# Transformer layer: half-step routed FFN, causal rotary attention, half-step routed FFN

A Trainium2 kernel in raw Bass, and a series of changes to it. Each change is traced through the code, then its result is given.

`build_tables` splits the weights into float16 high and low parts and makes the constant tables, then `ffn_phase`, `attention_phase` and a second `ffn_phase` run with DRAM tensors between them. In the attention phase every engine walks the same `schedule` of slots, each slot being one sample and one group of four heads, with later stages of a group lagging by one to three slots. The tensor engine fills three `mx_ps` banks in the order `MX_BANK`, and the vector engine reduces them in `maxima` to the row maxima `mx`. These are transposed, negated into `mneg` and written by DMA into rows 48 and 112 of `q_stack`, so that the second score matmul already carries the shift before `ACT.Exp`. Semaphores such as `mx_done` and `max_done`, with thresholds computed from the slot number `G`, order the engines.

## The inputs

The reference program's inputs, by name, type and shape:

~~~text
L0_attn_x: float32 [32, 512, 256]
L0_attn_Wqkv: float32 [768, 256]
L0_attn_Wo: float32 [256, 256]
L0_ffn_Wr: float32 [256, 8]
L0_ffn_br: float32 [8]
L0_ffn_W1: float32 [8, 256, 256]
L0_ffn_b1: float32 [8, 256]
L0_ffn_W2: float32 [8, 256, 256]
L0_ffn_b2: float32 [8, 256]
~~~

## The kernel

This version passes the check below. Parts that the changes do not touch are left out, as marked.

~~~python
from contextlib import ExitStack
import concourse.bass as bass
from concourse import mybir
ALU = mybir.AluOpType
ACT = mybir.ActivationFunctionType
AX_X = mybir.AxisListType.X
F32 = mybir.dt.float32
F16 = mybir.dt.float16
BF16 = mybir.dt.bfloat16
I32 = mybir.dt.int32
U32 = mybir.dt.uint32
P = 128
B, T, D = 32, 512, 256
E, TOP_K = 8, 2
NT = T // P
NC = D // P
EPS = 1e-5
H = 16
DH = D // H
GH = 4
MX_BANK = (0, 1, 0, 1, 2, 0, 1, 2, 0, 1, 2)
TURN_BANK = 2
FIRST_SLOT = -6
HALF = 0.5
class At:
    def __init__(self, k, c):
        self.k, self.c = k, c
    def __add__(self, n):
        return At(self.k, self.c + n)
    @property
    def par(self):
        return self.c % 2
    @property
    def half(self):
        return self.k + self.c // 2
    @property
    def b(self):
        return self.k * 2 + self.c
def wait(eng, sem, value):
    if isinstance(value, int) and value <= 0:
        return
    eng.wait_ge(sem, value)
def hold(sp, issue, sem, value):
    if isinstance(value, int) and value <= 0:
        return
    sp.wait_ge(sem, value)
    sp.sem_inc(issue, 1)
# ... lines 48 to 50 left out
    def __init__(self, hi, lo):
        self.hi, self.lo = hi, lo
TERMS = (("hi", "hi"), ("lo", "hi"), ("hi", "lo"))
def over_samples(eng, step):
    step(At(0, 0), first=True, last=False)
    step(At(0, 1), first=False, last=False)
    with eng.Fori(0, (B - 4) // 2) as k:
        step(At(k, 2), first=False, last=False)
        step(At(k, 3), first=False, last=False)
    step(At(0, B - 2), first=False, last=False)
    step(At(0, B - 1), first=False, last=True)
def layernorm_stats(nc, dve, stats_step, stats_done, b, x, stats, pair, ve):
    for t in range(NT):
# ... lines 64 to 67 left out
    nc.vector.tensor_tensor(pair[:, 1, :], stats[:, :, 1], stats[:, :, 4], ALU.subtract)
    nc.vector.tensor_tensor(pair[:, 2, :], stats[:, :, 2], stats[:, :, 5], ALU.add).then_inc(stats_step, 1)
    dve.wait_ge(stats_step, 3 * b + 2)
    nc.vector.tensor_scalar(ve[:, 1, :], pair[:, 0, :], -0.5, None, ALU.mult)
    nc.vector.tensor_tensor(pair[:, 3, :], pair[:, 1, :], pair[:, 1, :], ALU.mult)
    nc.vector.tensor_scalar(pair[:, 4, :], pair[:, 2, :], 1.0 / D, EPS, ALU.mult, ALU.add).then_inc(stats_step, 1)
    dve.wait_ge(stats_step, 3 * b + 3)
    nc.vector.scalar_tensor_tensor(out=ve[:, 0, :], in0=pair[:, 3, :], scalar=0.25, in1=pair[:, 4, :],
                                   op0=ALU.mult, op1=ALU.add).then_inc(stats_done, 1)
def build_tables(nc, tab, W1, W2, b1T, WqkvT, WoT):
    with ExitStack() as ctx:
        sb = lambda n, s, d: ctx.enter_context(nc.sbuf_tensor(n, s, d))
        sem = lambda n: ctx.enter_context(nc.semaphore(n))
        w1f = sb("w1_stage", [P, E, NC * D], F32)
        w2f = sb("w2_stage", [P, E, NC * D], F32)
        qkvf = sb("qkv_stage", [P, NC, 3 * D], F32)
        wof = sb("wo_stage", [P, NC, D], F32)
        loaded = {n: sem(f"{n}_loaded") for n in ("w1", "w2", "b1", "qkv", "wo")}
        ident_zeroed = sem("ident_zeroed")
        w1_hi, w2_hi, small_hi, tables_done = sem("w1_hi"), sem("w2_hi"), sem("small_hi"), sem("tables_done")
        block = ctx.enter_context(nc.Block())
        @block.sync
        def _(sp):
            sp.dma_start(w1f[:].rearrange("p e (c n) -> p e c n", c=NC),
                         W1.rearrange("e (c p) n -> p e c n", p=P)).then_inc(loaded["w1"], 16)
            sp.dma_start(w2f[:].rearrange("p e (c n) -> p e c n", c=NC),
                         W2.rearrange("e (c p) n -> p e c n", p=P)).then_inc(loaded["w2"], 16)
            sp.dma_start(tab.b1[:], b1T).then_inc(loaded["b1"], 16)
            sp.wait_ge(loaded["b1"], 16)
        @block.scalar
        def _(act):
            act.dma_start(qkvf[:], WqkvT.rearrange("(c p) n -> p c n", p=P)).then_inc(loaded["qkv"], 16)
            act.dma_start(wof[:], WoT.rearrange("(c p) n -> p c n", p=P)).then_inc(loaded["wo"], 16)
            act.wait_ge(loaded["w1"], 16)
            nc.scalar.activation(tab.w1.hi[:], w1f[:], ACT.Copy).then_inc(w1_hi, 1)
            act.wait_ge(loaded["qkv"], 16)
            nc.scalar.activation(tab.qkv.hi[:], qkvf[:], ACT.Copy).then_inc(small_hi, 1)
            act.wait_ge(loaded["wo"], 16)
            nc.scalar.activation(tab.wo.hi[:], wof[:], ACT.Copy).then_inc(small_hi, 1)
        @block.vector
        def _(dve):
            dve.wait_ge(loaded["w2"], 16)
            nc.vector.tensor_copy(tab.w2.hi[:], w2f[:]).then_inc(w2_hi, 1)
            dve.wait_ge(w1_hi, 1)
            nc.vector.tensor_tensor(tab.w1.lo[:], w1f[:], tab.w1.hi[:], ALU.subtract).then_inc(tables_done, 1)
            dve.wait_ge(w2_hi, 1)
            nc.vector.tensor_tensor(tab.w2.lo[:], w2f[:], tab.w2.hi[:], ALU.subtract).then_inc(tables_done, 1)
            dve.wait_ge(small_hi, 2)
            nc.vector.tensor_tensor(tab.qkv.lo[:], qkvf[:], tab.qkv.hi[:], ALU.subtract).then_inc(tables_done, 1)
            nc.vector.tensor_tensor(tab.wo.lo[:], wof[:], tab.wo.hi[:], ALU.subtract).then_inc(tables_done, 1)
            dve.wait_ge(tables_done, 8)
        @block.gpsimd
        def _(pool):
            nc.gpsimd.memset(tab.ident[:], 0.0).then_inc(ident_zeroed, 1)
            nc.gpsimd.memset(tab.minus_half[:], -0.5).then_inc(tables_done, 1)
            nc.gpsimd.memset(tab.quarter[:], HALF / TOP_K).then_inc(tables_done, 1)
            nc.gpsimd.memset(tab.identb[:], 0.0).then_inc(ident_zeroed, 1)
            nc.gpsimd.memset(tab.mask[:], 0.0).then_inc(ident_zeroed, 1)
            pool.wait_ge(ident_zeroed, 3)
            nc.gpsimd.affine_select(out=tab.ident[:], in_=tab.ident[:], compare_op=ALU.not_equal, fill=1.0,
                                    base=0, pattern=[[-1, P]], channel_multiplier=1).then_inc(tables_done, 1)
            nc.gpsimd.affine_select(out=tab.identb[:], in_=tab.identb[:], compare_op=ALU.not_equal, fill=1.0,
                                    base=0, pattern=[[-1, P]], channel_multiplier=1).then_inc(ident_zeroed, 1)
            nc.gpsimd.affine_select(out=tab.mask[:], in_=tab.mask[:], compare_op=ALU.is_ge, fill=-1e30,
                                    base=0, pattern=[[-1, P]], channel_multiplier=1).then_inc(tables_done, 1)
            pool.wait_ge(ident_zeroed, 4)
def ffn_phase(nc, tag, tab, src, dst, Wr, br, b2):
    with ExitStack() as ctx:
        sb = lambda n, s, d: ctx.enter_context(nc.sbuf_tensor(f"{tag}_{n}", s, d))
        pb = lambda n, s, d: ctx.enter_context(nc.psum_tensor(f"{tag}_{n}", s, d))
        sem = lambda n: ctx.enter_context(nc.semaphore(f"{tag}_{n}"))
        row = sb("row", [B, D], F32)
        row_n = sb("row_n", [B, D], F32)
        row_stats = sb("row_stats", [B, 6], F32)
        row_mv = sb("row_mv", [B, 2], F32)
        row_ve = sb("row_ve", [B, 2], F32)
        row_rstd = sb("row_rstd", [B, 1], F32)
        rowT = sb("rowT", [P, NC, B], F32)
        wr = sb("wr", [P, NC, E], F32)
        brb = sb("brb", [B, E], F32)
        logits = sb("logits", [B, E], F32)
# ... lines 149 to 186 left out
        def load_x(sp, s):
            hold(sp, issue, xn_done, NT * s.b - NT)
            hold(sp, issue, res_ready, s.b - 1)
            sp.dma_start(x[s.par][:].rearrange("p t d -> p (t d)"),
                         src_v[bass.ds(s.b, 1)].rearrange("b p n -> p (b n)")).then_inc(x_loaded[s.par], 16)
        def route(sp, s, k):
            return sp.value_load(routes[0:1, bass.ds(s.b * TOP_K + k, 1)], min_val=0, max_val=E - 1)
# ... lines 194 to 215 left out
            def load_second(s, e):
                hold(sp, issue, y_done, 2 * s.b - 2)
                for k in range(TOP_K):
                    sp.dma_start(w2[s.par].hi[:, k, :], tab.w2.hi[:, bass.ds(e[k], 1), :]).then_inc(w2_loaded[s.par], 16)
                    sp.dma_start(w2[s.par].lo[:, k, :], tab.w2.lo[:, bass.ds(e[k], 1), :]).then_inc(w2_loaded[s.par], 16)
# ... lines 221 to 228 left out
            def store(s):
                hold(sp, issue, out_done, 2 * s.b + 2)
                sp.dma_start(dst_v[bass.ds(s.b, 1)].rearrange("b p n -> p (b n)"),
                             res[s.par][:].rearrange("p t d -> p (t d)")).then_inc(stored[s.par], 16)
# ... lines 233 to 242 left out
        @block.gpsimd
        def _(pool):
            pool.wait_ge(r_stats, 4)
            nc.gpsimd.tensor_tensor(row_rstd[:], row_ve[:, 0:1], tab.minus_half[0:B, 0:1], ALU.pow).then_inc(r_rstd, 1)
            pool.wait_ge(r_rstd, 1)
            nc.gpsimd.tensor_scalar(row_n[:], row[:], row_ve[:, 1:2], row_rstd[:, 0:1], ALU.add, ALU.mult).then_inc(r_norm, 1)
            def norm(s):
                pool.wait_ge(stats_done, s.b + 1)
                nc.gpsimd.tensor_tensor(rstd[:], ve[:, 0, :], tab.minus_half[:, 0:NT], ALU.pow).then_inc(rstd_done, 1)
                wait(pool, xT_done, NC * s.b)
                pool.wait_ge(rstd_done, s.b + 1)
                pool.sem_inc(norm_starts, 1)
                for t in range(NT):
                    nc.gpsimd.tensor_scalar(xn[:, t, :], x[s.par][:, t, :], ve[:, 1, t:t + 1], rstd[:, t:t + 1],
                                            ALU.add, ALU.mult).then_inc(xn_done, 1)
            def residual(s):
                pool.wait_ge(b2_loaded[s.par], 16 * TOP_K * (s.half + 1))
                pool.wait_ge(x_loaded[s.par], 16 * (s.half + 1))
                wait(pool, stored[s.par], 16 * s.half)
                nc.gpsimd.tensor_tensor(b2sum[:], b2s[s.par][:, 0, :], b2s[s.par][:, 1, :], ALU.add).then_inc(b2_step, 1)
                pool.wait_ge(b2_step, 2 * s.b + 1)
                nc.gpsimd.tensor_tensor(b2q[:], b2sum[:], tab.quarter[:], ALU.mult).then_inc(b2_step, 1)
                pool.wait_ge(b2_step, 2 * s.b + 2)
                nc.gpsimd.tensor_tensor(res[s.par][:], x[s.par][:],
                                        b2q[:].rearrange("p (t d) -> p t d", t=1).broadcast_to([P, NT, D]),
                                        ALU.add).then_inc(res_ready, 1)
            norm(At(0, 0))
            def step(s, first, last):
                if not last:
                    norm(s + 1)
                residual(s)
            over_samples(pool, step)
        @block.vector
        def _(dve):
# ... lines 277 to 280 left out
            dve.wait_ge(r_stats, 2)
            nc.vector.tensor_scalar(row_ve[:, 0:1], row_mv[:, 1:2], EPS, None, ALU.add).then_inc(r_stats, 1)
            nc.vector.tensor_scalar(row_ve[:, 1:2], row_mv[:, 0:1], -1.0, None, ALU.mult).then_inc(r_stats, 1)
            dve.wait_ge(r_T, 1)
            nc.vector.tensor_copy(rowT[:].rearrange("p c b -> p (c b)"), xT_ps[0][:, 0:NC * B]).then_inc(r_Tcopied, 1)
            dve.wait_ge(r_logits, 1)
            dve.wait_ge(wr_loaded, 32)
            nc.vector.tensor_tensor(logits[:], xT_ps[1][0:B, 0:E], brb[:], ALU.add).then_inc(r_Tcopied, 1)
            dve.wait_ge(r_Tcopied, 2)
            nc.vector.max(top[:], logits[:]).then_inc(r_top, 1)
            dve.wait_ge(r_top, 1)
            nc.vector.max_index(top_i[:], top[:], logits[:]).then_inc(r_top, 1)
            def norm_stats(s):
                dve.wait_ge(x_loaded[s.par], 16 * (s.half + 1))
                wait(dve, xn_done, NT * s.b)
                layernorm_stats(nc, dve, stats_step, stats_done, s.b, x[s.par], stats, pair, ve)
# ... lines 297 to 316 left out
            def output(s):
                dve.wait_ge(res_ready, s.b + 1)
                for g in range(2):
                    dve.wait_ge(y_done, 2 * s.b + g + 1)
                    r = res[s.par][:, 2 * g:2 * g + 2, :]
                    nc.vector.scalar_tensor_tensor(out=r, in0=y_ps[g][:], scalar=HALF / TOP_K, in1=r,
                                                   op0=ALU.mult, op1=ALU.add).then_inc(out_done, 1)
            over_samples(dve, step)
            output(At(0, B - 1))
# ... lines 326 to 401 left out
def attention_phase(nc, tab, src, dst, cos, sin):
    with ExitStack() as ctx:
        sb = lambda n, s, d: ctx.enter_context(nc.sbuf_tensor(f"at_{n}", s, d))
        pb = lambda n, s, d: ctx.enter_context(nc.psum_tensor(f"at_{n}", s, d))
        sem = lambda n: ctx.enter_context(nc.semaphore(f"at_{n}"))
# ... lines 407 to 412 left out
        pair = sb("pair", [P, 5, NT], F32)
        ve = sb("ve", [P, 2, NT], F32)
        rstd = sb("rstd", [P, NT], F32)
        xT = Split(sb("xThi", [P, NC, T], F16), sb("xTlo", [P, NC, T], F16))
        swapped = [sb(f"swapped{i}", [P, T], F32) for i in range(2)]
        by_cos = [sb(f"by_cos{i}", [P, T], F32) for i in range(2)]
        by_sin = [sb(f"by_sin{i}", [P, T], F32) for i in range(2)]
        rotated = [sb(f"rotated{i}", [P, T], F32) for i in range(2)]
        qk = Split(sb("qk_hi", [P, 4, T], F16), sb("qk_lo", [P, 4, T], F16))
        q_stack = [sb(f"q_stack{i}", [P, H, T], F16) for i in range(2)]
        k_stack = [sb(f"k_stack{i}", [P, H // 2, T], F16) for i in range(2)]
        v = [sb(f"v{i}", [P, NT, H, 2 * DH], F32) for i in range(2)]
        mx = [sb(f"mx{i}", [P, GH, NT], F32) for i in range(2)]
        mneg = [sb(f"mneg{i}", [NT * GH, P], F16) for i in range(2)]
        probs = sb("probs", [P, 10, T], F32)
        o32 = sb("o32", [P, T], F32)
        inverse = sb("inverse", [P, NT * GH], F32)
        on = [sb(f"on{i}", [P, NT, D], F32) for i in range(2)]
        oT = Split(sb("oT_hi", [P, NC, T], F16), sb("oT_lo", [P, NC, T], F16))
        res = [sb(f"res{i}", [P, NT, D], F32) for i in range(2)]
        st_ps = [pb(f"st_ps{i}", [P, T], F32) for i in range(2)]
        mx_ps = [pb(f"mx_ps{i}", [P, T], F32) for i in range(3)]
        pv_ps = pb("pv_ps", [P, T], F32)
        x_ps = [pb(f"x_ps{i}", [P, T], F32) for i in range(2)]
        image = nc.dram_tensor("qk_image", (4, D, T), F16, kind="Internal").ap()
        tables_loaded, stacks_zeroed, stacks_set, consts_set = sem("tables_loaded"), sem("stacks_zeroed"), sem("stacks_set"), sem("consts_set")
        x_loaded, q_written, k_written, q_stacked = sem("x_loaded"), sem("q_written"), sem("k_written"), sem("q_stacked")
        k_stacked, stats_step, stats_done, rstd_done = sem("k_stacked"), sem("stats_step"), sem("stats_done"), sem("rstd_done")
        xn_starts, xn_done, xT_done, xT_hi = sem("xn_starts"), sem("xn_done"), sem("xT_done"), sem("xT_hi")
        xT_lo, qk_done, rope_in, sin_done = sem("xT_lo"), sem("qk_done"), sem("rope_in"), sem("sin_done")
        rope_done, qk_hi, qk_lo, v_done = sem("rope_done"), sem("qk_hi"), sem("qk_lo"), sem("v_done")
        v_copied, mx_done, max_done, mt_done = sem("v_copied"), sem("mx_done"), sem("max_done"), sem("mt_done")
        mt_copied, st_done, exp_done, masked = sem("mt_copied"), sem("st_done"), sem("exp_done"), sem("masked")
        pv_done, o_copied, o_turned, inverse_done = sem("pv_done"), sem("o_copied"), sem("o_turned"), sem("inverse_done")
        on_done, oT_done, oT_hi, oT_lo = sem("on_done"), sem("oT_done"), sem("oT_hi"), sem("oT_lo")
        o_done, res_done, issue, mask_starts = sem("o_done"), sem("res_done"), sem("issue"), sem("mask_starts")
        res_loaded = [sem(f"res_loaded{i}") for i in range(2)]
        stored = [sem(f"stored{i}") for i in range(2)]
        rows_set = [sem(f"rows_set{i}") for i in range(2)]
        block = ctx.enter_context(nc.Block())
        src_v = src.rearrange("b (t p) d -> b p t d", p=P)
        dst_v = dst.rearrange("b (t p) d -> b p t d", p=P)
        def schedule(eng, slot):
            for g in (2, 3):
                slot(At(0, -2), g)
            for c in range(-1, 3):
                for g in range(4):
                    slot(At(0, c), g)
            with eng.Fori(0, (B - 6) // 2) as k:
                for c in (3, 4):
                    for g in range(4):
                        slot(At(k, c), g)
            for c in range(B - 3, B + 1):
                for g in range(4):
                    slot(At(0, c), g)
            slot(At(0, B + 1), 0)
        def group(G):
            return not isinstance(G, int) or 0 <= G < B * 4
        def sample(s):
            return not isinstance(s.b, int) or 0 <= s.b < B
        def of_group(s, g, lag):
            return s + (g - lag) // 4, (g - lag) % 4
        @block.sync
        def _(sp):
            sp.dma_start(cos_t[:], cos).then_inc(tables_loaded, 16)
            sp.dma_start(sin_t[:], sin).then_inc(tables_loaded, 16)
            def read_stack(stack, heads, part, rows):
                for par in range(2):
                    for at, lo in enumerate(rows):
                        img = image[2 * part + lo].rearrange("(j a r) n -> a r j n", a=2, r=DH)[par]
                        sp.dma_start(stack[64 * par + DH * at:64 * par + DH * at + DH, heads(par), :], img).then_inc(
                            k_stacked if part else q_stacked, 16)
            def slot(s, g):
                G = 4 * s.b + g
                if isinstance(G, int) and G == FIRST_SLOT + 1:
                    sp.wait_ge(stacks_zeroed, 6)
                    for i in range(2):
                        for par in range(2):
                            sp.dma_start(k_stack[i][64 * par + 48:64 * par + 49, :, :], ones[:]).then_inc(stacks_set, 16)
                    sp.wait_ge(stacks_set, 64)
                if group(G - 1):
                    ps, pg = of_group(s, g, 1)
                    hold(sp, issue, mt_copied, G)
                    for a in range(GH):
                        row = q_stack[ps.par][64 * (a % 2) + 48:64 * (a % 2) + 49, GH * pg + a, :]
                        sp.dma_start(row.rearrange("p (i n) -> p i n", i=NT), mneg[(g - 1) % 2][NT * a:NT * (a + 1), :]).then_inc(rows_set[(g - 1) % 2], 16)
                if g == 0 and sample(s + -2):
                    n = s + -2
                    hold(sp, issue, res_done, 2 * n.b + 2)
                    sp.dma_start(dst_v[bass.ds(n.b, 1)].rearrange("b p t d -> p (b t) d"),
                                 res[n.par][:]).then_inc(stored[n.par], 16)
                if g == 0 and sample(s + -1):
                    n = s + -1
                    hold(sp, issue, stored[n.par], 16 * n.half)
                    sp.dma_start(res[n.par][:],
                                 src_v[bass.ds(n.b, 1)].rearrange("b p t d -> p (b t) d")).then_inc(res_loaded[n.par], 16)
                if g == (1 if not isinstance(s.b, int) or s.b > -2 else 2) and sample(s + 2):
                    n = s + 2
                    hold(sp, issue, xn_done, NT * n.b)
                    sp.dma_start(x[:], src_v[bass.ds(n.b, 1)].rearrange("b p t d -> p (b t) d")).then_inc(x_loaded, 16)
                if g == 1 and sample(s + 1):
                    n = s + 1
                    hold(sp, issue, qk_lo, 4 * n.b + 2)
                    for part, t in ((0, qk.hi), (1, qk.lo)):
                        sp.dma_start(image[part].rearrange("(c p) n -> p c n", p=P), t[:, 0:2, :]).then_inc(q_written, 16)
                if g == 2 and sample(s + 1):
                    n = s + 1
                    hold(sp, issue, st_done, 40 * (n.b - 1))
                    hold(sp, issue, q_written, 32 * (n.b + 1))
                    read_stack(q_stack[n.par], lambda par: slice(par, H, 2), 0, (0, 0, 1))
                    for par in range(2):
                        sp.dma_start(q_stack[n.par][64 * par + 48:64 * par + 49, par::2, :], zeros[:]).then_inc(q_stacked, 16)
                    hold(sp, issue, qk_lo, 4 * n.b + 4)
                    for part, t in ((2, qk.hi), (3, qk.lo)):
                        sp.dma_start(image[part].rearrange("(c p) n -> p c n", p=P), t[:, 2:4, :]).then_inc(k_written, 16)
                if g == 3 and sample(s + 1):
                    n = s + 1
                    hold(sp, issue, k_written, 32 * (n.b + 1))
                    read_stack(k_stack[n.par], lambda par: slice(0, H // 2), 1, (0, 1, 0))
                    hold(sp, issue, k_stacked, 96 * (n.b + 1))
                    hold(sp, issue, q_stacked, 128 * (n.b + 1))
# ... lines 534 to 537 left out
        def _(pool):
            nc.gpsimd.memset(ones[:], 1.0).then_inc(stacks_zeroed, 1)
            nc.gpsimd.memset(zeros[:], 0.0).then_inc(stacks_zeroed, 1)
            def mask(G, at, ap, dims):
                pool.sem_inc(mask_starts, 1)
                nc.gpsimd.affine_select(out=ap, in_=ap, compare_op=ALU.is_ge, fill=0.0, base=0,
                                        pattern=[[0, d] for d in dims] + [[1, P]], channel_multiplier=-1).then_inc(masked, 1)
            def rope(n, t):
                idx = 4 * n.b + t
                pool.wait_ge(rope_in, idx + 1)
                nc.gpsimd.tensor_tensor(by_sin[t % 2][:], swapped[t % 2][:], sin_t[:], ALU.mult).then_inc(sin_done, 1)
                wait(pool, qk_lo, idx - 1)
                pool.wait_ge(sin_done, idx + 1)
                nc.gpsimd.tensor_tensor(rotated[t % 2][:], by_cos[t % 2][:], by_sin[t % 2][:], ALU.add).then_inc(rope_done, 1)
            pool.wait_ge(tables_loaded, 32)
            def slot(s, g):
                G = 4 * s.b + g
                if group(G - 2):
                    pool.wait_ge(exp_done, 10 * (G - 2) + 4)
                    mask(G, 0, probs[:, 0:4, 0:P], (4,))
                if g < 2 and sample(s + 1):
                    rope(s + 1, 2 * g)
                if g == 2 and sample(s + 2):
                    n = s + 2
                    pool.wait_ge(stats_done, n.b + 1)
                    nc.gpsimd.tensor_tensor(rstd[:], ve[:, 0, :], tab.minus_half[:, 0:NT], ALU.pow).then_inc(rstd_done, 1)
                    wait(pool, xT_done, NC * n.b)
                    pool.wait_ge(rstd_done, n.b + 1)
                    pool.sem_inc(xn_starts, 1)
                    for t in range(NT):
                        nc.gpsimd.tensor_scalar(xn[:, t, :], x[:, t, :], ve[:, 1, t:t + 1], rstd[:, t:t + 1],
                                                ALU.add, ALU.mult).then_inc(xn_done, 1)
                if group(G - 2):
                    pool.wait_ge(exp_done, 10 * (G - 2) + 8)
                    mask(G, 1, probs[:, 4:8, 0:P], (4,))
                    mask(G, 2, probs[:, 4:8, 3 * P:4 * P], (4,))
                    pool.wait_ge(exp_done, 10 * (G - 2) + 10)
                    mask(G, 3, probs[:, 8:10, :].rearrange("p c (a n) -> p (c a) n", a=2)[:, :, 0:P], (4,))
                if g < 2 and sample(s + 1):
                    rope(s + 1, 2 * g + 1)
            schedule(pool, slot)
        @block.vector
        def _(dve):
            for i in range(2):
                nc.vector.memset(v[i][:], 1.0).then_inc(consts_set, 1)
            def begin_rope(n, t):
                idx = 4 * n.b + t
                dve.wait_ge(qk_done, idx + 1)
                wait(dve, rope_done, idx - 1)
                nc.vector.tensor_tensor(by_cos[t % 2][:], x_ps[t % 2][:], cos_t[:], ALU.mult)
                nc.vector.stream_shuffle(swapped[t % 2][:], x_ps[t % 2][:], [i ^ 1 for i in range(32)]).then_inc(rope_in, 1)
            def rope_low(n, t):
                dve.wait_ge(qk_hi, 4 * n.b + t + 1)
                wait(dve, q_written if t < 2 else k_written, 32 * n.b)
                nc.vector.tensor_tensor(qk.lo[:, t, :], rotated[t % 2][:], qk.hi[:, t, :], ALU.subtract).then_inc(qk_lo, 1)
            def maxima(s, g, n):
                G = 4 * s.b + g
                dve.wait_ge(mx_done, 11 * G + n + 1)
                if n == 0:
                    wait(dve, mt_done, G - 1)
                bank = mx_ps[MX_BANK[n]]
                out = mx[g % 2]
                if n < 4:
                    o_ap, i_ap = out[:, n, 3:4], bank[:]
                elif n < 8:
                    o_ap, i_ap = out[:, n - 4, 2:3], bank[:, 0:3 * P]
                elif n < 10:
                    a = 2 * (n - 8)
                    o_ap, i_ap = out[:, a:a + 2, 1], bank[:].rearrange("p (a n) -> p a n", a=2)
                else:
                    o_ap, i_ap = out[:, :, 0], bank[:].rearrange("p (a n) -> p a n", a=4)
                nc.vector.tensor_reduce(o_ap, i_ap, AX_X, ALU.max).then_inc(max_done, 1)
            dve.wait_ge(tables_loaded, 32)
            dve.wait_ge(consts_set, 2)
            def normalise_output(s, g):
                G = 4 * s.b + g
                os, og = of_group(s, g, 3)
                turned = pv_ps[:].rearrange("p (i a d) -> p i a d", i=NT, a=GH)
                dve.wait_ge(o_turned, G - 2)
                nc.vector.reciprocal(inverse[:].rearrange("p (i a) -> p i a", i=NT), turned[:, :, :, DH]).then_inc(inverse_done, 1)
                wait(dve, oT_done, NC * (os.b - 1))
                dve.wait_ge(inverse_done, G - 2)
                for i in range(NT):
                    ins = nc.vector.tensor_tensor(
                        on[os.par][:, i, GH * DH * og:GH * DH * (og + 1)].rearrange("p (a d) -> p a d", a=GH),
                        turned[:, i, :, 0:DH],
                        inverse[:, GH * i:GH * i + GH].rearrange("p (a d) -> p a d", d=1).broadcast_to([P, GH, DH]), ALU.mult)
                ins.then_inc(on_done, 1)
            def low_of(lo, hi, n, c, hi_done, lo_done):
                dve.wait_ge(hi_done, NC * n.b + c + 1)
                nc.vector.tensor_tensor(lo[:, c, :], x_ps[c][:], hi[:, c, :], ALU.subtract).then_inc(lo_done, 1)
            def slot(s, g):
                G = 4 * s.b + g
                for n in range(11):
                    if group(G):
                        maxima(s, g, n)
                    if g in (1, 2) and sample(s + 1) and n in (0, 3):
                        rope_low(s + 1, 2 * (g - 1) + (n == 3))
                    if group(G - 3) and n == 5:
                        normalise_output(s, g)
                    if g < 2 and sample(s + 1) and n in (2, 6):
                        begin_rope(s + 1, 2 * g + (n == 6))
                    if g == 2 and sample(s + 2) and n == 1:
                        dve.wait_ge(x_loaded, 16 * ((s + 2).b + 1))
                        wait(dve, xn_done, NT * (s + 2).b)
                        layernorm_stats(nc, dve, stats_step, stats_done, (s + 2).b, x, stats, pair, ve)
                    if isinstance(G, int) and G == FIRST_SLOT and n == 2:
                        for i in range(2):
                            nc.vector.memset(q_stack[i][:], 0.0).then_inc(stacks_zeroed, 1)
                            nc.vector.memset(k_stack[i][:], 0.0).then_inc(stacks_zeroed, 1)
                    if g == 3 and sample(s + 2) and n in (1, 2):
                        low_of(xT.lo, xT.hi, s + 2, n - 1, xT_hi, xT_lo)
                    if g == 3 and sample(s + -1) and n in (5, 7):
                        low_of(oT.lo, oT.hi, s + -1, int(n == 7), oT_hi, oT_lo)
                    if g == 3 and sample(s + -1) and n == 10:
                        add_residual(s + -1, 0)
                    if g == 0 and sample(s + -2) and n == 0:
                        add_residual(s + -2, 1)
            def add_residual(n, j):
                dve.wait_ge(res_loaded[n.par], 16 * (n.half + 1))
                dve.wait_ge(o_done, 2 * n.b + j + 1)
                r = res[n.par][:, 2 * j:2 * j + 2, :]
                nc.vector.tensor_tensor(r, x_ps[j][:].rearrange("p (t d) -> p t d", t=2), r, ALU.add).then_inc(res_done, 1)
            schedule(dve, slot)
        @block.scalar
        def _(act):
            def exps(G, cs):
                for c in cs:
                    wait(act, pv_done, 4 * (G - 3) + (1 if c < 4 else 3 if c < 8 else 4))
                    act.wait_ge(st_done, 10 * (G - 2) + c + 1)
                    nc.scalar.activation(probs[:, c, :], st_ps[c % 2][:], ACT.Exp, scale=DH ** -0.5).then_inc(exp_done, 1)
            def rope_high(n, t):
                act.wait_ge(rope_done, 4 * n.b + t + 1)
                wait(act, q_written if t < 2 else k_written, 32 * n.b)
                nc.scalar.activation(qk.hi[:, t, :], rotated[t % 2][:], ACT.Copy).then_inc(qk_hi, 1)
            act.wait_ge(consts_set, 2)
            def high_of(hi, n, c, ps_done, hi_done):
                act.wait_ge(ps_done, NC * n.b + c + 1)
                nc.scalar.activation(hi[:, c, :], x_ps[c][:], ACT.Copy).then_inc(hi_done, 1)
            def slot(s, g):
                G = 4 * s.b + g
                for n in range(10):
                    if group(G - 2):
                        exps(G, [n])
                    if g in (1, 2) and sample(s + 1) and n in (0, 2):
                        rope_high(s + 1, 2 * (g - 1) + (n == 2))
                    if group(G - 1) and n == 1:
                        act.wait_ge(mt_done, G)
                        wait(act, rows_set[(g - 3) % 2], 64 * (2 * s.b + (g - 3) // 2 + 1))
                        nc.scalar.activation(mneg[(g - 1) % 2][:], mx_ps[TURN_BANK][0:NT * GH, 0:P], ACT.Copy, scale=-1.0).then_inc(mt_copied, 1)
                    if group(G - 3) and n == 3:
                        act.wait_ge(pv_done, 4 * (G - 2))
                        wait(act, o_turned, G - 3)
                        nc.scalar.activation(o32[:], pv_ps[:], ACT.Copy).then_inc(o_copied, 1)
                    if g == 3 and sample(s + 2) and n in (0, 1):
                        wait(act, v_done, 2 * (s + 2).b)
                        high_of(xT.hi, s + 2, n, xT_done, xT_hi)
                    if g == 2 and sample(s + 1) and n in (4, 7):
                        v_copy(s + 1, int(n == 7))
                    if g == 3 and sample(s + -1) and n in (4, 5):
                        wait(act, o_done, 2 * (s + -1).b)
                        high_of(oT.hi, s + -1, n - 4, oT_done, oT_hi)
            def v_copy(n, j):
# ... lines 701 to 705 left out
                ins.then_inc(v_copied, 1)
            schedule(act, slot)
        @block.tensor
        def _(pe):
            def part(t, p):
                return t.hi if p == "hi" else t.lo
            def turn_maxima(s, g):
                G = 4 * s.b + g
                pe.wait_ge(max_done, 11 * G)
                nc.tensor.transpose(mx_ps[TURN_BANK][0:NT * GH, 0:P], mx[(g - 1) % 2][:].rearrange("p a i -> p (a i)"),
                                    tab.ident[:]).then_inc(mt_done, 1)
            def max_scores(s, g, n):
                G = 4 * s.b + g
                if n == 4:
                    wait(pe, mt_copied, G)
                else:
                    wait(pe, max_done, 11 * G + (-2, -1, 1, 2, None, 3, 4, 5, 6, 7, 8)[n])
                if n == 0:
                    pe.wait_ge(q_stacked, 128 * (s.b + 1))
                    pe.wait_ge(k_stacked, 96 * (s.b + 1))
                bank = mx_ps[MX_BANK[n]]
                i, heads = (3, [n]) if n < 4 else (2, [n - 4]) if n < 8 else (1, [2 * n - 16, 2 * n - 15]) if n < 10 else (0, range(4))
                w = (i + 1) * P
                for at, a in enumerate(heads):
                    h = GH * g + a
                    nc.tensor.matmul(bank[:, at * w:at * w + w], q_stack[s.par][:, h, i * P:(i + 1) * P],
                                     k_stack[s.par][:, h // 2, 0:w], start=True, stop=False)
                    ins = nc.tensor.matmul(bank[:, at * w + i * P:at * w + w], tab.identb[:], tab.mask[:], start=False, stop=True)
                ins.then_inc(mx_done, 1)
            def scores(s, g, c):
                G = 4 * s.b + g - 2
                ss, sg = of_group(s, g, 2)
                bank = st_ps[c % 2]
                wait(pe, exp_done, 10 * G + c - 1)
                if c == 0:
                    pe.wait_ge(rows_set[g % 2], 64 * (2 * s.b + (g - 2) // 2 + 1))
                h = GH * sg + (c % 4 if c < 8 else 2 * (c - 8))
                work = [(h, 0, 0, 0)] if c < 4 else [(h, 1, P, 0), (h, 3, 3 * P, 3 * P)] if c < 8 else \
                    [(h, 2, 2 * P, 0), (h + 1, 2, 2 * P, 2 * P)]
                for hh, kt, q0, col in work:
                    ins = nc.tensor.matmul(bank[:, col:col + T - q0], k_stack[ss.par][:, hh // 2, kt * P:(kt + 1) * P],
                                           q_stack[ss.par][:, hh, q0:T], start=True, stop=True)
                ins.then_inc(st_done, 1)
            def probs_v(s, g, lag, nth, kt):
                G = 4 * s.b + g - lag
# ... lines 751 to 755 left out
                pe.wait_ge(masked, 4 * G + nth + 1)
                for a in range(GH):
                    p = (probs[:, a, :], probs[:, 4 + a, 0:3 * P], probs[:, 8 + a // 2, (a % 2) * 2 * P:(a % 2) * 2 * P + 2 * P],
                         probs[:, 4 + a, 3 * P:])[kt]
                    ins = nc.tensor.matmul(pv_ps[32 * a:32 * a + 32, kt * P:T], v[ss.par][:, kt, GH * sg + a, :], p,
                                           start=(kt == 0), stop=(nth == 3), tile_position=(0, 32 * a))
                ins.then_inc(pv_done, 1)
            def project_qk(n, t, half):
# ... lines 764 to 768 left out
                if t >= 2 and not half:
                    pe.wait_ge(rope_in, idx - 1)
                for i, (wp, xp) in enumerate(TERMS):
                    ins = nc.tensor.matmul(x_ps[t % 2][:], part(tab.qkv, wp)[:, int(half), t * P:(t + 1) * P],
                                           part(xT, xp)[:, int(half), :], start=(i == 0 and not half), stop=(i == 2 and half))
# ... lines 774 to 793 left out
            def turn_output(s, g):
                G = 4 * s.b + g
# ... lines 796 to 821 left out
            def slot(s, g):
                G = 4 * s.b + g
                cur, run = group(G), group(G - 2)
                if isinstance(G, int) and G == 0:
                    pe.wait_ge(stacks_set, 64)
                before = group(G - 3)
                for n in range(11):
                    if run and n < 10:
                        scores(s, g, n)
                    if cur:
                        max_scores(s, g, n)
                    if n == 2 and before:
                        probs_v(s, g, 3, 1, 1)
                    if n == 1 and group(G - 1):
                        turn_maxima(s, g)
                    if n == 2 and before:
                        probs_v(s, g, 3, 2, 3)
                        probs_v(s, g, 3, 3, 2)
                    if n == 5 and before:
                        turn_output(s, g)
                    if g < 2 and sample(s + 1) and n in (0, 1, 4, 5):
                        project_qk(s + 1, 2 * g + (n > 3), half=(n in (1, 5)))
                    if g == 2 and sample(s + 1) and n in (0, 1, 4, 5):
                        project_v(s + 1, (0, 1, 4, 5).index(n))
                    if g == 3 and sample(s + 2) and n == 0:
                        transposes(s + 2)
                    if run and n == 8:
                        probs_v(s, g, 2, 0, 0)
                    if g == 3 and sample(s + -1) and n == 4:
                        transpose_o(s + -1, s)
                    if g == 3 and sample(s + -1) and n >= 9:
                        project_o(s + -1, 2 * (n - 9))
                        project_o(s + -1, 2 * (n - 9) + 1)
            schedule(pe, slot)
def program(nc, x, WqkvT, WoT, Wr, br, W1, b1T, W2, b2, cos, sin, out):
    with ExitStack() as ctx:
        sb = lambda n, s, d: ctx.enter_context(nc.sbuf_tensor(n, s, d))
        tab = Tables()
        tab.w1 = Split(sb("w1_hi", [P, E, NC * D], F16), sb("w1_lo", [P, E, NC * D], F16))
        tab.w2 = Split(sb("w2_hi", [P, E, NC * D], F16), sb("w2_lo", [P, E, NC * D], F16))
        tab.b1 = sb("b1_table", [P, E, NC], F32)
        tab.qkv = Split(sb("qkv_hi", [P, NC, 3 * D], F16), sb("qkv_lo", [P, NC, 3 * D], F16))
        tab.wo = Split(sb("wo_hi", [P, NC, D], F16), sb("wo_lo", [P, NC, D], F16))
        tab.ident = sb("ident", [P, P], F32)
        tab.identb = sb("identb", [P, P], BF16)
        tab.mask = sb("mask", [P, P], BF16)
        tab.quarter = sb("quarter", [P, D], F32)
        tab.minus_half = sb("minus_half", [P, NT], F32)
        build_tables(nc, tab, W1, W2, b1T, WqkvT, WoT)
        x1 = nc.dram_tensor("after_ffn1", (B, T, D), F32, kind="Internal").ap()
        x2 = nc.dram_tensor("after_attention", (B, T, D), F32, kind="Internal").ap()
        ffn_phase(nc, "f1", tab, x, x1, Wr, br, b2)
        attention_phase(nc, tab, x1, x2, cos, sin)
        ffn_phase(nc, "f2", tab, x2, out, Wr, br, b2)
_OUT = ((B, T, D), "float32")
def kernel(L0_attn_x, L0_attn_Wqkv, L0_attn_Wo, L0_ffn_Wr, L0_ffn_br, L0_ffn_W1, L0_ffn_b1, L0_ffn_W2, L0_ffn_b2):
    import numpy as np
    import concourse.bacc as bacc
    from concourse.bass_utils import run_bass_kernel_spmd
    freqs = np.exp(np.float32(-np.log(10000.0)) * np.arange(0, DH, 2, dtype=np.float32) / np.float32(DH)).astype(np.float32)
    angles = np.arange(T, dtype=np.float32)[None, :] * freqs[(np.arange(P) % DH) // 2][:, None]
# ... lines 883 to 895 left out
    }
    nc = bacc.Bacc("TRN2", target_bir_lowering=False, num_devices=1)
    arrays, args = {}, []
    for name, a in ins.items():
        a = np.ascontiguousarray(a)
        arrays[f"in_{name}"] = a
        args.append(nc.dram_tensor(f"in_{name}", a.shape, mybir.dt.from_np(a.dtype), kind="ExternalInput").ap())
    args.append(nc.dram_tensor("out_0", _OUT[0], mybir.dt.from_np(np.dtype(_OUT[1])), kind="ExternalOutput").ap())
# ... lines 904 to 907 left out
~~~

## The check

Each version is built for the chip and then run in the instruction-level simulator with its race detector on. The run must end, and the outputs must be finite and agree with the reference within bounds. A version can fail by a data race (a PSUM bank conflict among them), a semaphore race, a deadlock, NaN or inf, wrong values, a read of memory that it has not written, or a refusal by the build. The simulator fills memory that was never written with NaN and refuses most reads of bytes that still belong to an earlier tile.

## Change 1, to the kernel above

This one passes the check and is taken as given; a later change starts from it.

~~~diff
--- before.py
+++ after.py
@@ -22,6 +22,7 @@
 TURN_BANK = 2
 FIRST_SLOT = -6
 HALF = 0.5
+LOWEST = -3.0e38
 class At:
     def __init__(self, k, c):
         self.k, self.c = k, c
@@ -728,9 +729,8 @@
                 w = (i + 1) * P
                 for at, a in enumerate(heads):
                     h = GH * g + a
-                    nc.tensor.matmul(bank[:, at * w:at * w + w], q_stack[s.par][:, h, i * P:(i + 1) * P],
-                                     k_stack[s.par][:, h // 2, 0:w], start=True, stop=False)
-                    ins = nc.tensor.matmul(bank[:, at * w + i * P:at * w + w], tab.identb[:], tab.mask[:], start=False, stop=True)
+                    ins = nc.tensor.matmul(bank[:, at * w:at * w + w], q_stack[s.par][:, h, i * P:(i + 1) * P],
+                                           k_stack[s.par][:, h // 2, 0:w], start=True, stop=True)
                 ins.then_inc(mx_done, 1)
             def scores(s, g, c):
                 G = 4 * s.b + g - 2
~~~

## Change 2, on top of change 1

~~~diff
--- before.py
+++ after.py
@@ -22,7 +22,6 @@
 TURN_BANK = 2
 FIRST_SLOT = -6
 HALF = 0.5
-LOWEST = -3.0e38
 class At:
     def __init__(self, k, c):
         self.k, self.c = k, c
@@ -122,16 +121,12 @@
             nc.gpsimd.memset(tab.ident[:], 0.0).then_inc(ident_zeroed, 1)
             nc.gpsimd.memset(tab.minus_half[:], -0.5).then_inc(tables_done, 1)
             nc.gpsimd.memset(tab.quarter[:], HALF / TOP_K).then_inc(tables_done, 1)
-            nc.gpsimd.memset(tab.identb[:], 0.0).then_inc(ident_zeroed, 1)
             nc.gpsimd.memset(tab.mask[:], 0.0).then_inc(ident_zeroed, 1)
-            pool.wait_ge(ident_zeroed, 3)
+            pool.wait_ge(ident_zeroed, 2)
             nc.gpsimd.affine_select(out=tab.ident[:], in_=tab.ident[:], compare_op=ALU.not_equal, fill=1.0,
                                     base=0, pattern=[[-1, P]], channel_multiplier=1).then_inc(tables_done, 1)
-            nc.gpsimd.affine_select(out=tab.identb[:], in_=tab.identb[:], compare_op=ALU.not_equal, fill=1.0,
-                                    base=0, pattern=[[-1, P]], channel_multiplier=1).then_inc(ident_zeroed, 1)
-            nc.gpsimd.affine_select(out=tab.mask[:], in_=tab.mask[:], compare_op=ALU.is_ge, fill=-1e30,
+            nc.gpsimd.affine_select(out=tab.mask[:, T - P:T], in_=tab.mask[:, T - P:T], compare_op=ALU.is_ge, fill=-1e30,
                                     base=0, pattern=[[-1, P]], channel_multiplier=1).then_inc(tables_done, 1)
-            pool.wait_ge(ident_zeroed, 4)
 def ffn_phase(nc, tag, tab, src, dst, Wr, br, b2):
     with ExitStack() as ctx:
         sb = lambda n, s, d: ctx.enter_context(nc.sbuf_tensor(f"{tag}_{n}", s, d))
@@ -456,14 +451,7 @@
         def schedule(eng, slot):
             for g in (2, 3):
                 slot(At(0, -2), g)
-            for c in range(-1, 3):
-                for g in range(4):
-                    slot(At(0, c), g)
-            with eng.Fori(0, (B - 6) // 2) as k:
-                for c in (3, 4):
-                    for g in range(4):
-                        slot(At(k, c), g)
-            for c in range(B - 3, B + 1):
+            for c in range(-1, B + 1):
                 for g in range(4):
                     slot(At(0, c), g)
             slot(At(0, B + 1), 0)
@@ -863,8 +851,7 @@
         tab.qkv = Split(sb("qkv_hi", [P, NC, 3 * D], F16), sb("qkv_lo", [P, NC, 3 * D], F16))
         tab.wo = Split(sb("wo_hi", [P, NC, D], F16), sb("wo_lo", [P, NC, D], F16))
         tab.ident = sb("ident", [P, P], F32)
-        tab.identb = sb("identb", [P, P], BF16)
-        tab.mask = sb("mask", [P, P], BF16)
+        tab.mask = sb("mask", [P, T], F32)
         tab.quarter = sb("quarter", [P, D], F32)
         tab.minus_half = sb("minus_half", [P, NT], F32)
         build_tables(nc, tab, W1, W2, b1T, WqkvT, WoT)
~~~

The change drops `tab.identb` and `LOWEST`, makes `tab.mask` a float32 [P, T] table triangular in its last P columns, and unrolls the loop in `schedule`. Two things are to be checked: whether every wait on `ident_zeroed` and `tables_done` matches the increments that remain, and whether the unrolled slots give every engine the same order and semaphore counts as the loop did.

In `build_tables` two memsets now increment `ident_zeroed`, those of `tab.ident` and `tab.mask`, and `pool.wait_ge(ident_zeroed, 2)` needs both before either `affine_select` starts. The removed wait for 4 belonged to the `tab.identb` select, whose increment left with it. `tables_done` receives four increments from the vector subtractions, two from the memsets of `tab.minus_half` and `tab.quarter` and two from the selects. That makes 8, the number in `dve.wait_ge(tables_done, 8)`. The matmul that paired `tab.identb` with `tab.mask` is already gone from `max_scores` in the version it starts from.

In the old `schedule` the edges gave samples -1 to 2 and 29 to 32, and 13 trips with `c` of 3 and 4 gave 2k + c, which is 3 to 28. `range(-1, B + 1)` yields -1 to 32 in that order, so both forms issue 2 + 136 + 1 = 139 slots. `At(0, c)` has `b` equal to c, and its `par` and `half` equal the loop's c % 2 and k + c // 2. For samples 3 to 28 G lies between 12 and 115, so `group` and `sample` return True as they did in the loop, and every engine meets the same order and the same thresholds.

Verdict: it passes the check.

Result: the version passed the check.

## Change 3, on top of change 2

~~~diff
--- before.py
+++ after.py
@@ -22,6 +22,7 @@
 TURN_BANK = 2
 FIRST_SLOT = -6
 HALF = 0.5
+LOWEST = -3.0e38
 class At:
     def __init__(self, k, c):
         self.k, self.c = k, c
@@ -421,6 +422,7 @@
         mx = [sb(f"mx{i}", [P, GH, NT], F32) for i in range(2)]
         mneg = [sb(f"mneg{i}", [NT * GH, P], F16) for i in range(2)]
         probs = sb("probs", [P, 10, T], F32)
+        masked_scores = sb("masked_scores", [P, T], F32)
         o32 = sb("o32", [P, T], F32)
         inverse = sb("inverse", [P, NT * GH], F32)
         on = [sb(f"on{i}", [P, NT, D], F32) for i in range(2)]
@@ -585,17 +587,13 @@
                 if n == 0:
                     wait(dve, mt_done, G - 1)
                 bank = mx_ps[MX_BANK[n]]
-                out = mx[g % 2]
-                if n < 4:
-                    o_ap, i_ap = out[:, n, 3:4], bank[:]
-                elif n < 8:
-                    o_ap, i_ap = out[:, n - 4, 2:3], bank[:, 0:3 * P]
-                elif n < 10:
-                    a = 2 * (n - 8)
-                    o_ap, i_ap = out[:, a:a + 2, 1], bank[:].rearrange("p (a n) -> p a n", a=2)
-                else:
-                    o_ap, i_ap = out[:, :, 0], bank[:].rearrange("p (a n) -> p a n", a=4)
-                nc.vector.tensor_reduce(o_ap, i_ap, AX_X, ALU.max).then_inc(max_done, 1)
+                i, heads = (3, [n]) if n < 4 else (2, [n - 4]) if n < 8 else (1, [2 * n - 16, 2 * n - 15]) if n < 10 else (0, range(GH))
+                w = (i + 1) * P
+                for at, a in enumerate(heads):
+                    ins = nc.vector.tensor_tensor_reduce(out=masked_scores[:, 0:w], in0=bank[:, at * w:at * w + w], in1=tab.mask[:, T - w:T],
+                                                         scale=1.0, scalar=LOWEST, op0=ALU.add, op1=ALU.max,
+                                                         accum_out=mx[g % 2][:, a, i:i + 1])
+                ins.then_inc(max_done, 1)
             dve.wait_ge(tables_loaded, 32)
             dve.wait_ge(consts_set, 2)
             def normalise_output(s, g):
~~~

The change replaces `tensor_reduce` in `maxima` with one `tensor_tensor_reduce` per head that adds `tab.mask`, writes the sums to the single buffer `masked_scores`, and accumulates the maximum into `mx`. Two things are to be checked: whether successive writes of `masked_scores` are ordered against each other, and whether the single `max_done` increment covers every head's read of `bank` and write of `mx`.

At G = 0, step n = 0 of `maxima` has i = 3 and w = 512, so it writes all of `masked_scores`. Step n = 1 writes the same 512 columns. Its only wait is `dve.wait_ge(mx_done, 11 * G + n + 1)`, here 2, an increment by the matmul into bank 1. That matmul waits for `max_done` at 11 * G - 1, here -1, which `wait` skips. Step 0 signals `max_done` 1, which the tensor engine first asks for at n = 2. No semaphore orders the two writes, since alternating banks let step 1 proceed without step 0. The race detector rejects this pair.

The second place holds. The heads of a step read disjoint columns of `bank` and write separate columns of `mx`, and `max_done` sits on the last one. A second fault lies there: the two heads of n = 8 and four of n = 10 overwrite `masked_scores` with no wait between them, but n = 1 comes earlier. The diff uses `masked_scores` only as `out=`, so a chip would lose nothing. The check's race detector still ends the run.

Verdict: it fails with a data race.

Result: the version failed with a data race.

~~~text
RaceCondition: Single-core race (core 0)
WRITE(at_masked_scores) without proper synchronization with prior op WRITE(at_masked_scores) which is DVE instruction #666, but this WRITE is only synchronized with DVE instructions through #665.
Prior Instruction I-6536 : DVE TENSOR_TENSOR_REDUCE_ADD_MAX wait:S[at_mx_done]>=1 out=[dt.float32@at_masked_scores_set:[[512, 128], [1, 512]], dt.float32@at_mx0_set+3:[[16, 128], [1, 1]]] in=[dt.float32@at_mx_ps0_set:[[512, 128], [1, 512]], dt.float32@mask_set:[[512, 128], [1, 512]], -300000000000000000000000000000000000000, 1] isa_opcode=174 verify=True op_name=TENSOR_TENSOR_REDUCE_ADD_MAX rd1_en=True subdim=0 shape=CustomDveShape.TTSS imm2=0.0 row=1 perf_max=0 stateful=False 
[cut]
~~~

## Change 4, on top of change 2

~~~diff
--- before.py
+++ after.py
@@ -22,6 +22,7 @@
 TURN_BANK = 2
 FIRST_SLOT = -6
 HALF = 0.5
+LOWEST = -3.0e38
 class At:
     def __init__(self, k, c):
         self.k, self.c = k, c
@@ -421,6 +422,7 @@
         mx = [sb(f"mx{i}", [P, GH, NT], F32) for i in range(2)]
         mneg = [sb(f"mneg{i}", [NT * GH, P], F16) for i in range(2)]
         probs = sb("probs", [P, 10, T], F32)
+        masked_scores = sb("masked_scores", [P, T], F32)
         o32 = sb("o32", [P, T], F32)
         inverse = sb("inverse", [P, NT * GH], F32)
         on = [sb(f"on{i}", [P, NT, D], F32) for i in range(2)]
@@ -451,7 +453,14 @@
         def schedule(eng, slot):
             for g in (2, 3):
                 slot(At(0, -2), g)
-            for c in range(-1, B + 1):
+            for c in range(-1, 3):
+                for g in range(4):
+                    slot(At(0, c), g)
+            with eng.Fori(0, (B - 6) // 2) as k:
+                for c in (3, 4):
+                    for g in range(4):
+                        slot(At(k, c), g)
+            for c in range(B - 3, B + 1):
                 for g in range(4):
                     slot(At(0, c), g)
             slot(At(0, B + 1), 0)
@@ -585,17 +594,13 @@
                 if n == 0:
                     wait(dve, mt_done, G - 1)
                 bank = mx_ps[MX_BANK[n]]
-                out = mx[g % 2]
-                if n < 4:
-                    o_ap, i_ap = out[:, n, 3:4], bank[:]
-                elif n < 8:
-                    o_ap, i_ap = out[:, n - 4, 2:3], bank[:, 0:3 * P]
-                elif n < 10:
-                    a = 2 * (n - 8)
-                    o_ap, i_ap = out[:, a:a + 2, 1], bank[:].rearrange("p (a n) -> p a n", a=2)
-                else:
-                    o_ap, i_ap = out[:, :, 0], bank[:].rearrange("p (a n) -> p a n", a=4)
-                nc.vector.tensor_reduce(o_ap, i_ap, AX_X, ALU.max).then_inc(max_done, 1)
+                i, heads = (3, [n]) if n < 4 else (2, [n - 4]) if n < 8 else (1, [2 * n - 16, 2 * n - 15]) if n < 10 else (0, range(GH))
+                w = (i + 1) * P
+                for at, a in enumerate(heads):
+                    ins = nc.vector.tensor_tensor_reduce(out=bank[:, at * w:at * w + w], in0=bank[:, at * w:at * w + w], in1=tab.mask[:, T - w:T],
+                                                         scale=1.0, scalar=LOWEST, op0=ALU.add, op1=ALU.max,
+                                                         accum_out=mx[g % 2][:, a, i:i + 1])
+                ins.then_inc(max_done, 1)
             dve.wait_ge(tables_loaded, 32)
             dve.wait_ge(consts_set, 2)
             def normalise_output(s, g):
~~~

The change restores the `Fori` loop in `schedule`, allocates `masked_scores`, and makes `maxima` add `tab.mask` with a per-head `tensor_tensor_reduce` that writes back into `bank`. Two things are to be checked: whether the in-place write of `bank` is ordered by `max_done` before the tensor engine refills it, and whether the loop and its edge slots cover every sample once with matching semaphore counts.

`maxima` waits for `mx_done` at 11 * G + n + 1, so the matmuls of step n are finished before the vector engine reads and overwrites that bank. Its heads take disjoint columns, two of 256 or four of 128 where there are several, and the Vector queue is strict FIFO, as `begin_rope` already assumes for `by_cos`, so `max_done` on the last head follows all of them. In `max_scores` step 5 refills bank 0 after 11 * G + 3, which is step 2; step 7 refills bank 2 after 11 * G + 5, which is step 4; step 0 waits for 11 * G - 2, the previous group's step 8. For n = 4, `mt_copied` at G follows `turn_maxima`, which waited for 11 * G. Every sum is written before its bank is refilled.

The edges give samples -1 to 2 and 29 to 32, and 13 trips of two give 3 to 28, each once. Groups 0 to 11 leave `max_done` at 132, or 11 * 12, at the loop's first slot. Each trip adds 88 while G grows by 8, ending at 1276, or 11 * 116, where sample 29 begins.

Verdict: it passes the check.

Result: the version passed the check.

## Change 5, on top of change 2

~~~diff
--- before.py
+++ after.py
@@ -22,6 +22,7 @@
 TURN_BANK = 2
 FIRST_SLOT = -6
 HALF = 0.5
+LOWEST = -3.0e38
 class At:
     def __init__(self, k, c):
         self.k, self.c = k, c
@@ -451,7 +452,14 @@
         def schedule(eng, slot):
             for g in (2, 3):
                 slot(At(0, -2), g)
-            for c in range(-1, B + 1):
+            for c in range(-1, 3):
+                for g in range(4):
+                    slot(At(0, c), g)
+            with eng.Fori(0, (B - 6) // 2) as k:
+                for c in (3, 4):
+                    for g in range(4):
+                        slot(At(k, c), g)
+            for c in range(B - 3, B + 1):
                 for g in range(4):
                     slot(At(0, c), g)
             slot(At(0, B + 1), 0)
@@ -585,17 +593,13 @@
                 if n == 0:
                     wait(dve, mt_done, G - 1)
                 bank = mx_ps[MX_BANK[n]]
-                out = mx[g % 2]
-                if n < 4:
-                    o_ap, i_ap = out[:, n, 3:4], bank[:]
-                elif n < 8:
-                    o_ap, i_ap = out[:, n - 4, 2:3], bank[:, 0:3 * P]
-                elif n < 10:
-                    a = 2 * (n - 8)
-                    o_ap, i_ap = out[:, a:a + 2, 1], bank[:].rearrange("p (a n) -> p a n", a=2)
-                else:
-                    o_ap, i_ap = out[:, :, 0], bank[:].rearrange("p (a n) -> p a n", a=4)
-                nc.vector.tensor_reduce(o_ap, i_ap, AX_X, ALU.max).then_inc(max_done, 1)
+                i, heads = (3, [n]) if n < 4 else (2, [n - 4]) if n < 8 else (1, [2 * n - 16, 2 * n - 15]) if n < 10 else (0, range(GH))
+                w = (i + 1) * P
+                for at, a in enumerate(heads):
+                    ins = nc.vector.tensor_tensor_reduce(out=bank[:, at * w:at * w + w], in0=bank[:, at * w:at * w + w], in1=tab.mask[:, T - w:T],
+                                                         scale=1.0, scalar=LOWEST, op0=ALU.add, op1=ALU.max,
+                                                         accum_out=mx[g % 2][:, a, i:i + 1])
+                ins.then_inc(max_done, 1)
             dve.wait_ge(tables_loaded, 32)
             dve.wait_ge(consts_set, 2)
             def normalise_output(s, g):
~~~

The change restores the `Fori` loop in `schedule` and makes `maxima` use a per-head `tensor_tensor_reduce` that adds `tab.mask`, overwrites the scores in `bank` and accumulates into `mx`. Two things are to be checked: whether `bank` can be read and overwritten by one instruction with `max_done` guarding its next use, and whether thresholds with a symbolic `G` match the counts reached in each iteration.

`bank` is a float32 PSUM tensor and is the only PSUM input; `tab.mask` lies in SBUF. The instruction has two tensor inputs of four bytes, so it handles one element per cycle, and each position is read before its own sum arrives. Vector writes leave the written-bits of PSUM alone, and the next matmul has `start=True`, so old sums are overwritten. The steps using bank 1 are n = 1, 3, 6 and 9, whose refills wait for `max_done` at 11 * G plus -1, 2, 4 and 7. Those are the counts after the previous group's step 9 and this group's steps 1, 3 and 6, the uses just before; in step 9, which has two heads, `max_done` sits on the last one, in a queue that is strict FIFO.

In the loop G = 4 * (2k + c) + g, so k = 0 starts at 12, when twelve groups have left `max_done` and `mx_done` at 132. A trip runs eight groups and adds 88, as 11 * G does for one k. `mt_done` gains one per slot, so the wait at G - 1 in step 0 covers the transpose of group G - 2, the previous user of `mx[g % 2]`. The symbolic thresholds match.

Verdict: it passes the check.

Result: the version passed the check.
